# A change to a kernel

A Trainium2 kernel in raw Bass. Each change is traced through the code before it is run; then its result is given, and at the end why.

## The inputs

From the reference program:

~~~python
kernel_name = 'mk_prb_d2_jaxref_r8_4517a7'
~~~

The reference program's inputs, by name, type and shape:

~~~text
L0_attn_h: float32 [16, 256, 128]
L0_attn_Wqvk: float32 [128, 384]
L0_attn_Wo: float32 [128, 128]
L0_ffn_router_w: float32 [8, 128]
L0_ffn_router_b: float32 [8]
L0_ffn_W: float32 [8, 128, 256]
L0_ffn_V: float32 [8, 128, 256]
L0_ffn_W_out: float32 [8, 256, 128]
L1_attn_Wq: float32 [8, 16, 16]
L1_attn_Wk: float32 [8, 16, 16]
L1_attn_Wv: float32 [8, 16, 16]
L1_attn_W1: float32 [128, 128]
L1_attn_W2: float32 [128, 128]
L1_attn_gn_w: float32 [128]
L1_attn_gn_b: float32 [128]
L1_ffn_Wr: float32 [128, 8]
L1_ffn_br: float32 [8]
L1_ffn_W1: float32 [8, 128, 512]
L1_ffn_b1: float32 [8, 512]
L1_ffn_W2: float32 [8, 512, 128]
L1_ffn_b2: float32 [8, 128]
~~~

## The kernel

This version passes the check below. Parts that the changes do not touch are left out, as marked.

~~~python
from contextlib import ExitStack
import concourse.bass as bass
from concourse import mybir
F32 = mybir.dt.float32
F32R = mybir.dt.float32r
BF16 = mybir.dt.bfloat16
U32 = mybir.dt.uint32
ALU = mybir.AluOpType
ACT = mybir.ActivationFunctionType
AX = mybir.AxisListType
ds = bass.ds
P = 128
B, S, D = 16, 256, 128
N = B * S
NT = N // P
TB = S // P
# ... lines 17 to 27 left out
GH = 4
# ... lines 29 to 36 left out
BLK = 512
NB = N // BLK
TPB = BLK // P
LN0 = 4
PROJ1 = 2 * P + E
UNITS = E * FC
AHEAD = 3
def build(nc, a, out):
    ctx = ExitStack()
    with ctx:
        def sb(name, shape, dt=F32, where=ctx):
            return where.enter_context(nc.sbuf_tensor(name, shape, dt))
        def sem(name):
            return ctx.enter_context(nc.semaphore(name))
        def dram(name, shape, dt=F32):
            return nc.dram_tensor(name, shape, dt, kind="Internal").ap()
        q_parts = dram("q_parts", [B, 3, P, S], BF16)
        k_parts = dram("k_parts", [B, 3, 3, P, S], BF16)
# ... lines 55 to 66 left out
        before = sb("before", [P, P], BF16)
# ... lines 68 to 70 left out
        std = sb("std", [P, NT])
        rstd = sb("rstd", [P, NT])
        w1_raw = sb("w1_raw", [P, 2 * P + PROJ1])
        w1_qk = [sb(f"w1_qk_{i}", [P, 2 * P]) for i in ("hi", "lo")]
        w1_p = [sb(f"w1_p_{i}", [P, PROJ1]) for i in ("hi", "lo")]
        w2_a = sb("w2_a", [P, D])
        gn_w = sb("gn_w", [P, D])
        gn_b = sb("gn_b", [P, D])
# ... lines 79 to 84 stand in the diff
        era = ExitStack()
# ... lines 86 to 88 left out
        w_q = sb("w_q", [P, P], where=era)
        w_k = sb("w_k", [P, P], where=era)
# ... lines 91 to 123 left out
        with ExitStack() as part:
            tables = sb("tables", [P, 3, P], where=part)
# ... lines 126 to 143 stand in the diff
        gT = sb("gT", [P, 2 * P], where=era)
        with ExitStack() as part:
            logits1 = sb("logits1", [P, NT, E], where=part)
            gam = sb("gam", [P, 2, S], where=part)
            v1 = sb("v1", [P, NT, H1, HD1], where=part)
# ... lines 149 to 162 stand in the diff
                k1_st = sb("k1_st", [P, PAIRS, H1, S], BF16, where=sub)
                sc = sb("sc", [P, 2, 3, 512], where=sub)
                o1_ring = sb("o1_ring", [P, 2, S], where=sub)
                v1_ring = sb("v1_ring", [P, 2, TB, H1, HD1], where=sub)
                ret = sb("ret", [P, 4, TB, D], where=sub)
# ... lines 168 to 188 left out
        ps = ctx.enter_context(nc.psum_tensor("ps", [P, 8, 512], F32))
        x_in = [sem(f"x_in{c}") for c in range(LN0)]
        w_in, late_in = sem("w_in"), sem("late_in")
        zeroed = sem("zeroed")
        consts_ready = sem("consts_ready")
# ... lines 194 to 196 left out
        std_ready = sem("std_ready")
        rstd_ready = sem("rstd_ready")
        xn_ready = sem("xn_ready")
# ... lines 200 to 213 stand in the diff
        st_done, exp_done, pv_done, o_evac = sem("st_done"), sem("exp_done"), sem("pv_done"), sem("o_evac")
# ... lines 215 to 223 left out
        gathered = [sem(f"gathered{u}") for u in range(2)]
# ... lines 225 to 235 stand in the diff
            sem(n) for n in ("s1_done", "masked", "copied", "v1_here", "pv1_done", "o1_evac", "turned1", "ret_put"))
# ... lines 237 to 243 left out
        h_mm, f_done, f_hi, y_mm, yv, summed, acc_turned, x2_done = (
# ... lines 245 to 253 stand in the diff
        def plus(g, k): return g[0], g[1] + k
        def at(g, size): return g[1] % size
        def known(g): return isinstance(g[0], int)
        def run_slots(eng, total, slot, middle=None, peel=1, tail=0):
            for n in range(peel * RING):
# ... lines 259 to 280 left out
        def run_blocks(eng, body):
            body(0)
            with eng.Fori(1, NB - 1) as j:
                body(j)
            body(NB - 1)
        def r32(ap):
            return ap.bitcast(F32R)
# ... lines 288 to 305 stand in the diff
        ps_r1 = ps[:, 7, 0:S]
        ps_zt = ps[:, 7, S:2 * S]
# ... lines 308 to 315 stand in the diff
        ps_o = ps[:, 6, 0:S]
        ps_at = ps[:, 6, S:2 * S]
        ps_m = ps[0:2 * GH, 7, 0:P]
        q_rows = q_parts.rearrange("b i (d a h) t -> b (i d) a (h t)", d=HD0, a=2)
        k_rows = k_parts.rearrange("b j i (d a h) t -> b (j i d) a (h t)", d=HD0, a=2)
        @block.sync
        def _(sp):
            per = NT // LN0
            for c in range(LN0):
                sp.dma_start(x[:, c * per:(c + 1) * per, :], a["h"][:, c * per:(c + 1) * per, :]).then_inc(x_in[c], 16)
            for dst, name in ((tables[:, :, :], "tables"), (rank_e[:, :, :], "rank_e"), (w_o[:, :], "w_o"),
                              (w1_raw[:, :], "w1_raw"), (upto[:, :], "upto"), (w2_a[:, :], "w2_a"), (gn_w[:, :], "gn_w"),
# ... lines 328 to 338 stand in the diff
            sp.dma_start(w_dn[:, :, :, :], a["w_dn"]).then_inc(late_in, 16)
            with sp.Fori(1, B // 2) as ii:
# ... lines 341 to 348 stand in the diff
                    if st is q_st:
                        src = src.unsqueeze(0).broadcast_to([3, 3 * HD0, 2 * GH * S])
                    sp.dma_start(st[0:R0, r, :, :].rearrange("p h t -> p (h t)"), src).then_inc(stack_in[r], 16)
# ... lines 352 to 361 left out
            def bring_back(b, u):
# ... lines 363 to 366 left out
                sp.dma_start(den[:, :], o_heads[ds(b, 1), :, HD0, :].rearrange("o h (a t) -> (o h) a t", t=S * H0 // P)).then_inc(den_in, 16)
                sp.dma_start(wv_ring[:, u, :], o_heads[ds(b, 1), :, 0:HD0, :].rearrange("o h d t -> (o h) d t")).then_inc(wv_in[u], 16)
# ... lines 369 to 401 left out
            keep_inverse(B - 1)
# ... lines 403 to 422 stand in the diff
            def load_sequence(b, r):
                src, rows = q1_rows[ds(b, 1)].rearrange("o r c -> (o r) c"), 3 * HD1
                sp.dma_start(q1_st[0:2 * rows, r, :, :].rearrange("p h t -> p (h t)"),
                             src.unsqueeze(0).broadcast_to([2, rows, H1 * S])).then_inc(stack1_in[r], 16)
                sp.dma_start(q1_st[2 * rows:R1, r, :, :].rearrange("p h t -> p (h t)"), src[0:R1 - 2 * rows]).then_inc(stack1_in[r], 16)
# ... lines 428 to 440 left out
            def load_raw(name, e, u):
                sp.dma_start(w_raw[:, u, :], a[name][:, ds(e, 1), :].rearrange("p o f -> p (o f)")).then_inc(raw_in[u], 16)
# ... lines 443 to 456 left out
            def store(j):
                sp.wait_ge(x2_done, j + 1)
                sp.dma_start(out[ds(j * BLK, BLK)].rearrange("(t p) d -> p t d", p=P), x[:, ds(j * TPB, TPB), :]).then_inc(out_done, 16)
# ... lines 460 to 479 left out
# ... lines 480 to 493 stand in the diff
# ... lines 494 to 498 left out
            def keep_xn(b, u):
# ... lines 500 to 513 stand in the diff
            def put_values(b, u):
                for t in range(TB):
                    last = nc.gpsimd.tensor_copy(v_ring[:, u, t, :, 0:HD0],
                                                 v_all[:, ds(b * TB + t, 1), :, :].rearrange("p o h d -> p (o h) d"))
# ... lines 518 to 537 left out
            pool.wait_ge(xn_kept, B)
            scatter(0)
            for b in range(B - 1):
# ... lines 541 to 554 left out
# ... lines 555 to 563 stand in the diff
            run_pairs(pool, last_parts)
            def values(b, u):
                nc.gpsimd.tensor_copy(v1_ring[:, u, :, :, :], v1[:, ds(b * TB, TB), :, :]).then_inc(v1_here, 1)
# ... lines 567 to 575 stand in the diff
                if more(b, 2):
                    pool.wait_ge(pv1_done, b * 2 + 2)
                    values(b + 2, u % 2)
                if more(b, -1) and (not isinstance(b, int) or b >= 1):
                    pool.wait_ge(z_a, b)
                    tiles = z[:, 1 - u % 2, :, :]
                    nc.gpsimd.tensor_tensor(tiles, tiles, gn_w[:, :].unsqueeze(1).broadcast_to([P, TB, D]), ALU.mult).then_inc(z_b, 1)
                    pool.wait_ge(z_b, b)
                    nc.gpsimd.tensor_tensor(tiles, tiles, sg[:, ds((b - 1) * TB, TB), :], ALU.add).then_inc(z_done, 1)
                if u % 2 == 0 and more(b, 0):
                    e = b // 2 if isinstance(b, int) else halves[0] * 2 + u // 2
                    pool.wait_ge(w1_hi, e + 1)
                    nc.gpsimd.tensor_tensor(r32(w1_l[:, ds(e, 1), :].rearrange("p o f -> p (o f)")), w_raw[:, u // 2, :],
                                            w1_h[:, ds(e, 1), :].rearrange("p o f -> p (o f)"), ALU.subtract).then_inc(w1_lo, 1)
            halves = [0]
# ... lines 591 to 612 left out
            def body(j):
                for m in range(1, UNITS, 2):
# ... lines 615 to 620 left out
                    nc.gpsimd.tensor_tensor(r32(f_l[:, m % 4, :]), f[:, m % 4, :], f_h[:, m % 4, :], ALU.subtract).then_inc(f_lo[1], 1)
# ... lines 622 to 629 left out
        def _(act):
            for dst, name in ((ident[:, :], "ident"), (w_q[:, :], "w_q"), (w_k[:, :], "w_k"), (w_vr[:, :], "w_vr"), (rb0[:, :], "rb0")):
                act.dma_start(dst, a[name]).then_inc(w_in, 16)
            def deviation(c):
                act.wait_ge(var_ready, c + 1)
                tiles = slice(c * NT // LN0, (c + 1) * NT // LN0)
                nc.scalar.activation(std[:, tiles], var[:, tiles], ACT.Sqrt).then_inc(std_ready, 1)
            def turn_x(b, u):
                act.wait_ge(tr_done, b + 1)
                act.wait_ge(v_mm, b + 1)
                nc.scalar.activation(xT[:, u, :], ps_t(u), ACT.Copy).then_inc(xT_done, 1)
# ... lines 641 to 656 stand in the diff
                return b // 2 if isinstance(b, int) else pair[0]
            pair = [0]
            deviation(0)
            turn_x(0, 0)
            for b in range(LN0):
# ... lines 662 to 668 left out
            def negate_max(g):
# ... lines 670 to 672 left out
                nc.scalar.activation(m_neg[:, at(g, 4), :], ps_m, ACT.Copy, scale=-1.0).then_inc(mneg_done, 1)
            def put_attention(b, u):
                act.wait_ge(wo_mm, b + 1)
                if not isinstance(b, int) or b >= 2:
                    act.wait_ge(x_attn, b - 1)
                nc.scalar.activation(at_ring[:, u, :, :].rearrange("p t c -> p (t c)"), ps_at, ACT.Copy).then_inc(at_put, 1)
            def evacuate(g):
                act.wait_ge(pv_done, num(g) + 1)
# ... lines 681 to 686 stand in the diff
# ... lines 687 to 697 left out
            def middle():
                for c in range(SLOTS // 512):
                    act.wait_ge(xgt_mm, c + 1)
                    nc.scalar.activation(xgT[:, c * 512:(c + 1) * 512], ps[:, c, :], ACT.Copy).then_inc(xgt_put, 1)
# ... lines 702 to 720 left out
            act.wait_ge(var_ready, LN0 + 1)
            nc.scalar.activation(std[:, :], var[:, :], ACT.Sqrt).then_inc(std_ready, 1)
# ... lines 723 to 756 stand in the diff
                if past(g, 8):
                    act.wait_ge(z_a, div(g, 2) - 3)
                nc.scalar.activation(ret[:, g[1] // 2 % 4, :, g[1] % 2 * GH * HD1:(g[1] % 2 + 1) * GH * HD1]
                                     .rearrange("p t (h d) -> p t h d", h=GH),
                                     heads, ACT.Copy)
# ... lines 762 to 766 left out
            def evacuate1(g):
                act.wait_ge(pv1_done, num(g) + 1)
                if past(g, 2):
# ... lines 770 to 779 stand in the diff
# ... lines 780 to 785 left out
                if within(g, G1):
# ... lines 787 to 789 left out
                    nc.scalar.activation(sc[:, u, 2, :], ps_sc(u, 2), ACT.Copy).then_inc(copied, 1)
# ... lines 791 to 793 left out
                if b is not None:
# ... lines 795 to 797 left out
                    nc.scalar.activation(at1_ring[:, half_ring(g, 8), :, :].rearrange("p t c -> p (t c)"), ps_at1, ACT.Copy).then_inc(at_put, 1)
# ... lines 799 to 818 left out
            def body(j):
                for m in range(UNITS):
# ... lines 821 to 825 left out
                    nc.scalar.activation(f[:, m % 4, :], ps[:, m % 4, :], ACT.Relu, bias=b1[:, m:m + 1]).then_inc(f_done, 1)
            run_blocks(act, body)
        @block.vector
        def _(dve):
# ... lines 830 to 839 left out
            def scale_of(c):
                tiles = slice(c * NT // LN0, (c + 1) * NT // LN0)
                dve.wait_ge(std_ready, c + 1)
                nc.vector.reciprocal(rstd[:, tiles], std[:, tiles]).then_inc(rstd_ready, 1)
                dve.wait_ge(rstd_ready, c + 1)
            def normalise0(b, u):
                for v in range(TB):
# ... lines 847 to 864 stand in the diff
                if isinstance(b, int) and b == LN0 - 1:
# ... lines 866 to 877 stand in the diff
                instruction.then_inc(routed, 1)
                dve.wait_ge(routed, step[0])
            by_expert = [P, NT, E]
            dve.wait_ge(lg_put, B + CREDIT)
# ... lines 882 to 894 left out
            nc.vector.tensor_tensor(r_s[:, 0, 0, :], r_s[:, 3, 0, :], r_s[:, 2, 0, :], ALU.subtract).then_inc(pick_d, 1)
# ... lines 896 to 1018 left out
            dve.wait_ge(std_ready, LN0 + 1)
            nc.vector.reciprocal(rstd[:, :], std[:, :]).then_inc(rstd_ready, 1)
            dve.wait_ge(rstd_ready, LN0 + 1)
            def normalise(b, u):
                for v in range(TB):
                    t = b * TB + v
                    nc.vector.tensor_scalar(xn1_ring[:, u, v, :], x[:, ds(t, 1), :].rearrange("p o c -> p (o c)"),
# ... lines 1026 to 1059 stand in the diff
                    dve.wait_ge(s1_done, num(g) + 1)
                    if past(g, 2):
                        dve.wait_ge(pv1_done, num(g) - 1)
                    nc.vector.tensor_tensor(sc[:, u, 0:2, :].rearrange("p c (h t) -> p (c h) t", h=GH),
                                            ps[:, 3 * u:3 * u + 2, :].rearrange("p c (h t) -> p (c h) t", h=GH),
                                            upto[:, :].unsqueeze(1).broadcast_to([P, 2 * GH, P]), ALU.mult).then_inc(masked, 1)
# ... lines 1066 to 1073 left out
                if b is not None:
# ... lines 1075 to 1080 left out
                    nc.vector.tensor_tensor(z[:, v, :, :].rearrange("p t (h d) -> p t h d", h=H1),
                                            ret[:, (g[1] - 5) // 2 % 4, :, :].rearrange("p t (h d) -> p t h d", h=H1),
                                            rs1[:, v, :, :].unsqueeze(3).broadcast_to([P, TB, H1, HD1]), ALU.mult).then_inc(z_a, 1)
                b, v = due(g, 8), half_ring(g, 8)
                if b is not None:
                    dve.wait_ge(at_put, B + b + 1)
                    tiles = x[:, ds(b * TB, TB), :]
                    nc.vector.tensor_tensor(tiles, tiles, at1_ring[:, v, :, :], ALU.add).then_inc(x_attn, 1)
                if known(g) and num(g) < E:
# ... lines 1090 to 1096 stand in the diff
            dve.wait_ge(pick_e, 2)
            then(nc.vector.tensor_reduce(p1_s[:, 1, :], p1_x[:, 1, :, :], AX.X, ALU.add))
            then(nc.vector.reciprocal(p1_s[:, 2, :], p1_s[:, 1, :]))
            then(nc.vector.tensor_tensor(p1[:, :, :], p1_x[:, 1, :, :], p1_s[:, 2, :].unsqueeze(2).broadcast_to(by_expert), ALU.mult))
# ... lines 1101 to 1106 left out
            def keep_experts():
# ... lines 1108 to 1112 left out
                nc.vector.tensor_tensor(gates[:, :, :], up_to, p1[:, :, :], ALU.mult).then_inc(gates_done, 1)
            run_slots(dve, G1, slot, tail=TAIL1)
            def split_weights(e):
                dve.wait_ge(raw_in[e % 2], E // 2 * 16 + e // 2 * 16 + 16)
                nc.vector.tensor_copy(r32(w2_h[:, e, :]), w_raw[:, e % 2, :]).then_inc(w2_hi, 1)
# ... lines 1118 to 1137 left out
            def body(j):
                for m in range(UNITS):
# ... lines 1140 to 1145 left out
                    nc.vector.tensor_copy(r32(f_h[:, m % 4, :]), f[:, m % 4, :]).then_inc(f_hi, 1)
                    if m % 2 == 0:
                        dve.wait_ge(f_hi, n + 1)
                        nc.vector.tensor_tensor(r32(f_l[:, m % 4, :]), f[:, m % 4, :], f_h[:, m % 4, :], ALU.subtract).then_inc(f_lo[0], 1)
# ... lines 1150 to 1160 left out
        def _(pe):
            def transposes0(b, u):
                pe.wait_ge(xn_ready, (b + 1) * TB)
                for t in range(TB):
                    last = nc.tensor.transpose(ps_t(u)[:, t * P:(t + 1) * P], xn_ring[:, u, t, :], ident[:, :])
# ... lines 1166 to 1175 stand in the diff
                last.then_inc(v_mm, 1)
                if more(b, 2):
                    transposes0(b + 2, u)
            pe.wait_ge(w_in, 5 * 16)
# ... lines 1180 to 1186 stand in the diff
                                        start=True, stop=True)
# ... lines 1188 to 1309 left out
            def transposes(b, u):
                pe.wait_ge(xn_ready, (B + b + 1) * TB)
                pe.wait_ge(xl_put, b + 1)
                for t in range(TB):
                    last = nc.tensor.transpose(ps_t1(u)[:, t * P:(t + 1) * P], xn1_ring[:, u, t, :], ident[:, :])
                last.then_inc(tr_done, 1)
            def three(dst, lhs, rhs):
                for k, (i, j) in enumerate(((0, 0), (1, 0), (0, 1))):
                    last = nc.tensor.matmul(dst, r32(lhs[i]), r32(rhs[j]), start=(k == 0), stop=(k == 2))
# ... lines 1319 to 1334 stand in the diff
                products(b, u)
                if more(b, 2):
                    transposes(b + 2, u)
            run_pairs(pe, step)
# ... lines 1339 to 1366 left out
            def turn1(g):
                pe.wait_ge(o1_evac, num(g) + 1)
                if past(g, 1):
                    pe.wait_ge(ret_put, num(g))
# ... lines 1371 to 1377 stand in the diff
                b = due(g, 8)
# ... lines 1379 to 1414 left out
            def hidden(j, m):
                if m >= UNITS:
                    j, m = j + 1, m - UNITS
                n, (e, c) = j * UNITS + m, divmod(m, FC)
# ... lines 1419 to 1425 stand in the diff
                    if known_block(j) == 0:
# ... lines 1427 to 1468 left out
def prepare(inputs, np):
# ... lines 1470 to 1478 left out
    gam = np.stack([np.tile(gamma[:, None] ** k, (HD1, 1)) for k in (place[None, :], -place[None, :])], axis=1)
# ... lines 1480 to 1514 left out
~~~

## The check

Each version is built for the chip and then run in the instruction-level simulator with its race detector on. The run must end, and the outputs must be finite and agree with the reference within bounds. A version can fail by a data race, a semaphore race, a deadlock, NaN or inf, wrong values, a read of memory that it has not written, or a refusal by the build. The simulator fills memory that was never written with NaN and refuses most reads of bytes that still belong to an earlier tile. The race detector takes semaphore waits and drains, with what follows from them, as order. Queue order serves between TensorE's matmuls and transposes, except in the row-tile case below; on another engine it does not order a compute instruction's write after an earlier compute instruction's read, whatever the distance. It also counts as data races, when nothing orders them, two engines on one PSUM bank and 32-partition quadrant, reads included; two matmuls from different row tiles of one tiling mode into one bank and quadrant; and two Pool instructions in which different Q7 cores both read or both write the same 16 partitions, the cores being counted from each operand's start partition. A wait on an engine's compute instruction covers its earlier compute instructions. Most reads of SBUF or PSUM bytes last written under another tensor's name are refused, padding included.

## Change 1, to the kernel above

~~~diff
--- before.py
+++ after.py
@@ -79,6 +79,7 @@
         rb1 = sb("rb1", [P, E])
         rank_e = sb("rank_e", [P, 2, E])
         eps = sb("eps", [P, 1])
+        warm = sb("warm", [P, 1])
         rb1_s = sb("rb1_s", [P, H1])
         gates = sb("gates", [P, NT, E])
         pick_p = sb("pick_p", [P, 2, NT])
@@ -126,18 +127,15 @@
             stats = sb("stats", [P, NT, 6], where=part)
             xn_ring = sb("xn_ring", [P, 2, TB, D], where=part)
             xT = sb("xT", [P, 2, S], where=part)
-            qp = sb("qp", [P, 2, 3, S], BF16, where=part)
-            kp = sb("kp", [P, 2, 3, S], BF16, where=part)
-            q_rest = sb("q_rest", [P, 2, S], where=part)
-            k_rest = sb("k_rest", [P, 2, S], where=part)
+            qk_p = sb("qk_p", [P, 2, 2, 3, S], BF16, where=part)
+            qk_rest = sb("qk_rest", [P, 2, 2, S], where=part)
         with ExitStack() as part:
             o_ring = sb("o_ring", [P, 4, S], where=part)
             probs = sb("probs", [P, 2, 3, 512], where=part)
             stats1 = sb("stats1", [P, NT, 6], where=part)
         era.close()
         era = ExitStack()
-        xh = sb("xh", [P, N], where=era)
-        xl = sb("xl", [P, N], where=era)
+        x_hl = sb("x_hl", [P, 2, N], where=era)
         w1_h = sb("w1_h", [P, E, FH1], where=era)
         w1_l = sb("w1_l", [P, E, FH1], where=era)
         w_raw = sb("w_raw", [P, 2, FH1], where=era)
@@ -149,14 +147,10 @@
             sg = sb("sg", [P, NT, D], where=part)
             with ExitStack() as sub:
                 xn1_ring = sb("xn1_ring", [P, 2, TB, D], where=sub)
-                xr_h = sb("xr_h", [P, 2, S], where=sub)
-                xr_l = sb("xr_l", [P, 2, S], where=sub)
-                q1_s = sb("q1_s", [P, 2, S], where=sub)
-                k1_s = sb("k1_s", [P, 2, S], where=sub)
-                q1_rest = sb("q1_rest", [P, 2, S], where=sub)
-                k1_rest = sb("k1_rest", [P, 2, S], where=sub)
-                q1_p = sb("q1_p", [P, 2, 3, S], BF16, where=sub)
-                k1_p = sb("k1_p", [P, 2, 3, S], BF16, where=sub)
+                xr = sb("xr", [P, 2, 2, S], where=sub)
+                qk1_s = sb("qk1_s", [P, 2, 2, S], where=sub)
+                qk1_rest = sb("qk1_rest", [P, 2, 2, S], where=sub)
+                qk1_p = sb("qk1_p", [P, 2, 2, 3, S], BF16, where=sub)
                 sig1 = sb("sig1", [P, 2, TB, D], where=sub)
             with ExitStack() as sub:
                 q1_st = sb("q1_st", [P, PAIRS, H1, S], BF16, where=sub)
@@ -200,14 +194,10 @@
         xn_kept = sem("xn_kept")
         tr_done = sem("tr_done")
         xT_done = sem("xT_done")
-        q_mm, k_mm, v_mm = sem("q_mm"), sem("k_mm"), sem("v_mm")
-        q_hi, k_hi = sem("q_hi"), sem("k_hi")
-        q_res, k_res = sem("q_res"), sem("k_res")
-        q_mid, k_mid = sem("q_mid"), sem("k_mid")
-        q_lo, k_lo = sem("q_lo"), sem("k_lo")
+        v_mm = sem("v_mm")
+        qk_mm, qk_hi, qk_res, qk_mid, qk_lo = (sem(n) for n in ("qk_mm", "qk_hi", "qk_res", "qk_mid", "qk_lo"))
         v_put, lg_put = sem("v_put"), sem("lg_put")
-        q_stored = [sem(f"q_stored{u}") for u in range(2)]
-        k_stored = [sem(f"k_stored{u}") for u in range(2)]
+        qk_stored = [sem(f"qk_stored{u}") for u in range(2)]
         stack_in = [sem(f"stack_in{r}") for r in range(PAIRS)]
         s_done, max_done, mtr_done, mneg_done = sem("s_done"), sem("max_done"), sem("mtr_done"), sem("mneg_done")
         mrow_in = [sem(f"mrow_in{r}") for r in range(4)]
@@ -225,11 +215,10 @@
         x1_half = sem("x1_half")
         xh_put, xl_put = sem("xh_put"), sem("xl_put")
         x_kept = [sem(f"x_kept{u}") for u in range(2)]
-        q1_mm, k1_mm, p1_mm, q1_scaled, k1_scaled = (sem(n) for n in ("q1_mm", "k1_mm", "p1_mm", "q1_scaled", "k1_scaled"))
-        q1_hi, k1_hi, q1_res, k1_res, q1_mid, k1_mid, q1_lo, k1_lo = (
-            sem(n) for n in ("q1_hi", "k1_hi", "q1_res", "k1_res", "q1_mid", "k1_mid", "q1_lo", "k1_lo"))
-        q1_stored = [sem(f"q1_stored{u}") for u in range(2)]
-        k1_stored = [sem(f"k1_stored{u}") for u in range(2)]
+        p1_mm = sem("p1_mm")
+        qk1_mm, qk1_scaled, qk1_hi, qk1_res, qk1_mid, qk1_lo = (
+            sem(n) for n in ("qk1_mm", "qk1_scaled", "qk1_hi", "qk1_res", "qk1_mid", "qk1_lo"))
+        qk1_stored = [sem(f"qk1_stored{u}") for u in range(2)]
         v1_put, sg_put, lg1_put, sg_done = (sem(n) for n in ("v1_put", "sg_put", "lg1_put", "sg_done"))
         stack1_in = [sem(f"stack1_in{r}") for r in range(PAIRS)]
         s1_done, masked, copied, v1_here, pv1_done, o1_evac, turned1, ret_put = (
@@ -245,9 +234,7 @@
             sem(n) for n in ("h_mm", "f_done", "f_hi", "y_mm", "yv", "summed", "acc_turned", "x2_done"))
         f_lo = [sem("f_lo_even"), sem("f_lo_odd")]
         CREDIT = 2
-        credits = [q_res, k_res, q_lo, k_lo, v_mm, lg_put,
-                   xl_put, q1_scaled, k1_scaled, p1_mm, q1_res, k1_res, q1_lo, k1_lo, sg_done]
-        singles = [lg1_put]
+        credits = [qk_res, qk_lo, v_mm, lg_put, xl_put, qk1_scaled, qk1_res, qk1_lo, p1_mm, lg1_put, sg_done]
         block = ctx.enter_context(nc.Block())
         def num(g): return g[0] * RING + g[1]
         def div(g, by): return g[0] * (RING // by) + g[1] // by
@@ -288,18 +275,17 @@
         def run_pairs(eng, step, peel=0):
             for b in range(peel):
                 step(b, b % 2)
-            with eng.Fori(peel // 2, B // 2 - 1) as ii:
+            with eng.Fori(peel // 2, B // 2 - 2) as ii:
                 for u in range(2):
                     step(ii * 2 + u, u)
-            for u in range(2):
-                step(B - 2 + u, u)
+            for b in range(B - 4, B):
+                step(b, b % 2)
         def more(b, k):
             return not isinstance(b, int) or b + k < B
         def ps_t1(u): return ps[:, u, 0:S]
-        def ps_q1(u): return ps[:, 2 + u, 0:S]
-        def ps_k1(u): return ps[:, 4 + u, 0:S]
-        def ps_p1(t): return ps[:, 6 + t, 0:PROJ1]
-        p1_both = ps[:, 6:8, 0:PROJ1]
+        def ps_qk1(u): return ps[:, 2 + u, :]
+        def ps_p1(u, t): return ps[:, 4 + 2 * u + t, 0:PROJ1]
+        def p1_both(u): return ps[:, 4 + 2 * u:6 + 2 * u, 0:PROJ1]
         def ps_sc(u, c): return ps[:, 3 * u + c, :]
         ps_o1 = ps[:, 6, 0:S]
         ps_at1 = ps[:, 6, S:2 * S]
@@ -308,8 +294,7 @@
         TAIL1 = 7
         GATES = G1 - 5
         def ps_t(u): return ps[:, 4 * u, 0:S]
-        def ps_q(u): return ps[:, 4 * u + 1, 0:S]
-        def ps_k(u): return ps[:, 4 * u + 2, 0:S]
+        def ps_qk(u): return ps[:, 4 * u + 1, :]
         def ps_v(u): return ps[:, 4 * u + 3, 0:TB * (D + E)].rearrange("p (t c) -> p t c", t=TB)
         def ps_s(c): return ps[:, c, :]
         def ps_st(c): return ps[:, 3 + c, :]
@@ -328,11 +313,10 @@
                               (gn_b[:, :], "gn_b"), (rb1[:, :], "rb1")):
                 sp.dma_start(dst, a[name]).then_inc(late_in, 16)
             def keep_parts(b, u):
-                sp.wait_ge(q_lo, b + 1 + CREDIT)
-                sp.dma_start(q_parts[ds(b, 1)].rearrange("o i p t -> p (o i) t"), qp[:, u, :, :]).then_inc(q_stored[u], 16)
-                sp.wait_ge(k_lo, b + 1 + CREDIT)
+                sp.wait_ge(qk_lo, b + 1 + CREDIT)
+                sp.dma_start(q_parts[ds(b, 1)].rearrange("o i p t -> p (o i) t"), qk_p[:, u, 0, :, :]).then_inc(qk_stored[u], 16)
                 for i in range(3):
-                    sp.dma_start(k_parts[ds(b, 1), :, i].rearrange("o j p t -> p (o j) t"), kp[:, u, :, :]).then_inc(k_stored[u], 16)
+                    sp.dma_start(k_parts[ds(b, 1), :, i].rearrange("o j p t -> p (o j) t"), qk_p[:, u, 1, :, :]).then_inc(qk_stored[u], 16)
             keep_parts(0, 0)
             keep_parts(1, 1)
             sp.dma_start(w_up[:, :, :, :], a["w_up"]).then_inc(late_in, 16)
@@ -341,8 +325,7 @@
                 for u in range(2):
                     keep_parts(ii * 2 + u, u)
             for u in range(2):
-                sp.wait_ge(q_stored[u], 16 * (B // 2 + 1))
-                sp.wait_ge(k_stored[u], 48 * (B // 2 + 1))
+                sp.wait_ge(qk_stored[u], 64 * (B // 2 + 1))
             def load_pair(b, half, r):
                 for st, rows in ((q_st, q_rows), (k_st, k_rows)):
                     src = rows[ds(b, 1), :, half, :].rearrange("o r c -> (o r) c")
@@ -403,20 +386,21 @@
             spread_inverse(B - 1, 1)
             sp.wait_ge(x1_done, 8)
             sp.dma_start(gam[:, :, :], a["gam"]).then_inc(late_in, 16)
+            def keep_x(b, u):
+                sp.wait_ge(xl_put, b + 1 + CREDIT)
+                sp.dma_start(x_hl[:, :, ds(b * S, S)], xr[:, u, :, :]).then_inc(x_kept[u], 16)
             def keep_parts1(b, u):
-                sp.wait_ge(xl_put, b + 1 + CREDIT)
-                for src, dst in ((xr_h, xh), (xr_l, xl)):
-                    sp.dma_start(dst[:, ds(b * S, S)], src[:, u, :]).then_inc(x_kept[u], 16)
-                sp.wait_ge(q1_lo, b + 1 + CREDIT)
-                sp.dma_start(q_parts[ds(b, 1)].rearrange("o i p t -> p (o i) t"), q1_p[:, u, :, :]).then_inc(q1_stored[u], 16)
-                sp.wait_ge(k1_lo, b + 1 + CREDIT)
+                if more(b, 1):
+                    keep_x(b + 1, 1 - u)
+                sp.wait_ge(qk1_lo, b + 1 + CREDIT)
+                sp.dma_start(q_parts[ds(b, 1)].rearrange("o i p t -> p (o i) t"), qk1_p[:, u, 0, :, :]).then_inc(qk1_stored[u], 16)
                 for i, parts in enumerate((3, 3, 2)):
-                    sp.dma_start(k_parts[ds(b, 1), 0:parts, i].rearrange("o j p t -> p (o j) t"), k1_p[:, u, 0:parts, :]).then_inc(k1_stored[u], 16)
+                    sp.dma_start(k_parts[ds(b, 1), 0:parts, i].rearrange("o j p t -> p (o j) t"), qk1_p[:, u, 1, 0:parts, :]).then_inc(qk1_stored[u], 16)
+            keep_x(0, 0)
             run_pairs(sp, keep_parts1)
             for u in range(2):
-                sp.wait_ge(q1_stored[u], 16 * (B // 2 + 1))
-                sp.wait_ge(k1_stored[u], 48 * (B // 2 + 1))
-                sp.wait_ge(x_kept[u], 32 * (B // 2 + 1))
+                sp.wait_ge(qk1_stored[u], 64 * (B // 2 + 1))
+                sp.wait_ge(x_kept[u], 16 * (B // 2 + 1))
             sp.wait_ge(sg_done, B + CREDIT)
             q1_rows = q_parts.rearrange("b i (d h) t -> b (i d) (h t)", d=HD1)
             k1_rows = k_parts.rearrange("b j i (d h) t -> b (j i d) (h t)", d=HD1)
@@ -480,14 +464,10 @@
         def _(pool):
             for s in credits:
                 pool.sem_inc(s, CREDIT)
-            for s in singles:
-                pool.sem_inc(s, 1)
             for u in range(2):
-                pool.sem_inc(q_stored[u], 16)
-                pool.sem_inc(k_stored[u], 48)
-                pool.sem_inc(q1_stored[u], 16)
-                pool.sem_inc(k1_stored[u], 48)
-                pool.sem_inc(x_kept[u], 32)
+                pool.sem_inc(qk_stored[u], 64)
+                pool.sem_inc(qk1_stored[u], 64)
+                pool.sem_inc(x_kept[u], 16)
             nc.gpsimd.memset(v_ring[:, :, :, :, :], 1.0).then_inc(zeroed, 1)
             nc.gpsimd.memset(ones_h[:, :], 1.0).then_inc(zeroed, 1)
             nc.gpsimd.memset(zero[:, :], 0.0).then_inc(zeroed, 1)
@@ -500,14 +480,10 @@
                 pool.wait_ge(xn_ready, (b + 1) * TB)
                 nc.gpsimd.tensor_copy(xn[:, ds(b * TB, TB), :], xn_ring[:, u, :, :]).then_inc(xn_kept, 1)
             keep_xn(0, 0)
-            def last_parts0(b, u):
+            def keep_next(b, u):
                 if more(b, 1):
                     keep_xn(b + 1, 1 - u)
-                pool.wait_ge(q_mid, b + 1)
-                nc.gpsimd.tensor_tensor(qp[:, u, 2, :], q_rest[:, u, :], qp[:, u, 1, :], ALU.subtract).then_inc(q_lo, 1)
-                pool.wait_ge(k_mid, b + 1)
-                nc.gpsimd.tensor_tensor(kp[:, u, 2, :], k_rest[:, u, :], kp[:, u, 1, :], ALU.subtract).then_inc(k_lo, 1)
-            run_pairs(pool, last_parts0)
+            run_pairs(pool, keep_next)
             pool.dma_start(x_slots.rearrange("(c p) d -> p c d", p=P),
                            zero[:, :].unsqueeze(1).broadcast_to([P, SLOTS // P, D])).then_inc(scattered, 16)
             pool.dma_start(y_slots[SLOTS:SLOTS + P], zero[:, :]).then_inc(scattered, 16)
@@ -555,9 +531,8 @@
                 if 8 <= b < 15:
                     gather(b - 7)
             def last_parts(b, u):
-                for mid, lo, rest, part in ((q1_mid, q1_lo, q1_rest, q1_p), (k1_mid, k1_lo, k1_rest, k1_p)):
-                    pool.wait_ge(mid, b + 1)
-                    nc.gpsimd.tensor_tensor(part[:, u, 2, :], rest[:, u, :], part[:, u, 1, :], ALU.subtract).then_inc(lo, 1)
+                pool.wait_ge(qk1_mid, b + 1)
+                nc.gpsimd.tensor_tensor(qk1_p[:, u, :, 2, :], qk1_rest[:, u, :, :], qk1_p[:, u, :, 1, :], ALU.subtract).then_inc(qk1_lo, 1)
                 pool.wait_ge(sg_put, b + 1)
                 nc.gpsimd.tensor_tensor(sg[:, ds(b * TB, TB), :], sg[:, ds(b * TB, TB), :],
                                         gn_b[:, :].unsqueeze(1).broadcast_to([P, TB, D]), ALU.add).then_inc(sg_done, 1)
@@ -567,9 +542,8 @@
             pool.wait_ge(v1_put, 2 * B)
             pool.wait_ge(sg_done, B + CREDIT)
             for u in range(2):
-                pool.wait_ge(q1_stored[u], 16 * (B // 2 + 1))
-                pool.wait_ge(k1_stored[u], 48 * (B // 2 + 1))
-                pool.wait_ge(x_kept[u], 32 * (B // 2 + 1))
+                pool.wait_ge(qk1_stored[u], 64 * (B // 2 + 1))
+                pool.wait_ge(x_kept[u], 16 * (B // 2 + 1))
             for u in range(2):
                 values(u, u)
             def step(b, u):
@@ -641,16 +615,14 @@
             def parts0(b, u):
                 if more(b, 1):
                     turn_x(b + 1, 1 - u)
-                for mm, hi, bank, part, stored, n in ((q_mm, q_hi, ps_q, qp, q_stored, 16), (k_mm, k_hi, ps_k, kp, k_stored, 48)):
-                    act.wait_ge(mm, b + 1)
-                    act.wait_ge(stored[u], pair_of(b, u) * n + n)
-                    nc.scalar.activation(part[:, u, 0, :], bank(u), ACT.Copy).then_inc(hi, 1)
+                act.wait_ge(qk_mm, b + 1)
+                act.wait_ge(qk_stored[u], pair_of(b, u) * 64 + 64)
+                nc.scalar.activation(qk_p[:, u, :, 0, :], ps_qk(u).rearrange("p (c t) -> p c t", c=2), ACT.Copy).then_inc(qk_hi, 1)
                 act.wait_ge(v_mm, b + 1 + CREDIT)
                 nc.scalar.activation(v_all[:, ds(b * TB, TB), :, :].rearrange("p t h d -> p t (h d)"),
                                      ps_v(u)[:, :, 0:D], ACT.Copy).then_inc(v_put, 1)
-                for res, mid, rest, part in ((q_res, q_mid, q_rest, qp), (k_res, k_mid, k_rest, kp)):
-                    act.wait_ge(res, b + 1 + CREDIT)
-                    nc.scalar.activation(part[:, u, 1, :], rest[:, u, :], ACT.Copy).then_inc(mid, 1)
+                act.wait_ge(qk_res, b + 1 + CREDIT)
+                nc.scalar.activation(qk_p[:, u, :, 1, :], qk_rest[:, u, :, :], ACT.Copy).then_inc(qk_mid, 1)
                 if isinstance(b, int) and b + 1 < LN0:
                     deviation(b + 1)
             def pair_of(b, u):
@@ -681,6 +653,8 @@
                 if past(g, 4):
                     act.wait_ge(o_moved[at(g, 4)], div(g, 4) * 16)
                 nc.scalar.activation(o_ring[:, at(g, 4), :], ps_o, ACT.Copy).then_inc(o_evac, 1)
+            act.wait_ge(xn_kept, B)
+            act.wait_ge(qk_lo, B + CREDIT)
             for n in range(2):
                 negate_max((0, n))
             def slot(g, late=False):
@@ -723,34 +697,32 @@
             def high_x(b, u):
                 act.wait_ge(tr_done, B + b + 1)
                 act.wait_ge(p1_mm, b + 1)
-                act.wait_ge(x_kept[u], half_of(b, u) * 32 + 32)
-                nc.scalar.activation(r32(xr_h[:, u, :]), ps_t1(u), ACT.Copy).then_inc(xh_put, 1)
-            def half_of(b, u):
-                return b // 2 if isinstance(b, int) else halves[0] + (1 if u == 0 and halves[1] else 0)
-            halves = [0, False]
-            def parts(b, u, ii):
+                act.wait_ge(x_kept[u], pair_of(b, u) * 16 + 16)
+                nc.scalar.activation(r32(xr[:, u, 0, :]), ps_t1(u), ACT.Copy).then_inc(xh_put, 1)
+            def parts(b, u):
                 if more(b, 1):
-                    halves[:] = [ii, u == 1]
+                    pair[0] += u
                     high_x(b + 1, 1 - u)
-                for scaled, hi, src, part, stored, n in ((q1_scaled, q1_hi, q1_s, q1_p, q1_stored, 16),
-                                                         (k1_scaled, k1_hi, k1_s, k1_p, k1_stored, 48)):
-                    act.wait_ge(scaled, b + 1 + CREDIT)
-                    act.wait_ge(stored[u], ii * n + n)
-                    nc.scalar.activation(part[:, u, 0, :], src[:, u, :], ACT.Copy).then_inc(hi, 1)
+                    pair[0] -= u
+                act.wait_ge(qk1_scaled, b + 1 + CREDIT)
+                act.wait_ge(qk1_stored[u], pair_of(b, u) * 64 + 64)
+                nc.scalar.activation(qk1_p[:, u, :, 0, :], qk1_s[:, u, :, :], ACT.Copy).then_inc(qk1_hi, 1)
                 act.wait_ge(p1_mm, b + 1 + CREDIT)
                 act.wait_ge(sg_done, b + 1)
-                nc.scalar.activation(sig1[:, u, :, :], p1_both[:, :, D:2 * D], ACT.Sigmoid).then_inc(v1_put, 1)
-                nc.scalar.activation(v1[:, ds(b * TB, TB), :, :].rearrange("p t h d -> p t (h d)"), p1_both[:, :, 0:D], ACT.Copy)\
+                nc.scalar.activation(sig1[:, u, :, :], p1_both(u)[:, :, D:2 * D], ACT.Sigmoid).then_inc(v1_put, 1)
+                nc.scalar.activation(v1[:, ds(b * TB, TB), :, :].rearrange("p t h d -> p t (h d)"), p1_both(u)[:, :, 0:D], ACT.Copy)\
                     .then_inc(v1_put, 1)
-                for res, mid, rest, part in ((q1_res, q1_mid, q1_rest, q1_p), (k1_res, k1_mid, k1_rest, k1_p)):
-                    act.wait_ge(res, b + 1 + CREDIT)
-                    nc.scalar.activation(part[:, u, 1, :], rest[:, u, :], ACT.Copy).then_inc(mid, 1)
+                act.wait_ge(qk1_res, b + 1 + CREDIT)
+                nc.scalar.activation(qk1_p[:, u, :, 1, :], qk1_rest[:, u, :, :], ACT.Copy).then_inc(qk1_mid, 1)
+            act.wait_ge(std_ready, LN0 + 1)
+            nc.scalar.activation(warm[:, :], std[:, 0:1], ACT.Sigmoid)
             high_x(0, 0)
             with act.Fori(0, B // 2 - 1) as ii:
+                pair[0] = ii
                 for u in range(2):
-                    parts(ii * 2 + u, u, ii)
+                    parts(ii * 2 + u, u)
             for u in range(2):
-                parts(B - 2 + u, u, B // 2 - 1)
+                parts(B - 2 + u, u)
             def put_heads(g):
                 heads = ps_r1.rearrange("p (t h r) -> p t h r", t=TB, h=GH)[:, :, :, 0:HD1]
                 act.wait_ge(turned1, num(g) + 1)
@@ -770,10 +742,9 @@
                     act.wait_ge(turned1, num(g) - 1)
                 nc.scalar.activation(o1_ring[:, at(g, 2), :], ps_o1, ACT.Copy).then_inc(o1_evac, 1)
             for u in range(2):
-                act.wait_ge(q1_stored[u], 16 * (B // 2 + 1))
-                act.wait_ge(k1_stored[u], 48 * (B // 2 + 1))
-                act.wait_ge(x_kept[u], 32 * (B // 2 + 1))
-            act.wait_ge(lg1_put, B + 1)
+                act.wait_ge(qk1_stored[u], 64 * (B // 2 + 1))
+                act.wait_ge(x_kept[u], 16 * (B // 2 + 1))
+            act.wait_ge(lg1_put, B + CREDIT)
             def slot(g, late=False):
                 u = at(g, 2)
                 b = due(g, 5)
@@ -847,18 +818,23 @@
                     t = b * TB + v
                     nc.vector.tensor_scalar(xn_ring[:, u, v, :], x[:, ds(t, 1), :].rearrange("p o c -> p (o c)"),
                                             moments[:, ds(t, 1), 0], rstd[:, ds(t, 1)], ALU.subtract, ALU.mult).then_inc(xn_ready, 1)
+            def low0(b, u):
+                dve.wait_ge(qk_mid, b + 1)
+                nc.vector.tensor_tensor(qk_p[:, u, :, 2, :], qk_rest[:, u, :, :], qk_p[:, u, :, 1, :], ALU.subtract).then_inc(qk_lo, 1)
             def parts0(b, u):
-                if more(b, 2):
-                    dve.wait_ge(tr_done, b + 1)
-                    dve.wait_ge(xn_kept, b + 1)
-                    normalise0(b + 2, u)
-                for hi, lo, part, rest, bank, res in ((q_hi, q_lo, qp, q_rest, ps_q, q_res), (k_hi, k_lo, kp, k_rest, ps_k, k_res)):
-                    dve.wait_ge(hi, b + 1)
-                    dve.wait_ge(lo, b + 1)
-                    nc.vector.tensor_tensor(rest[:, u, :], bank(u), part[:, u, 0, :], ALU.subtract).then_inc(res, 1)
+                dve.wait_ge(qk_hi, b + 1)
+                dve.wait_ge(qk_lo, b + 1)
+                nc.vector.tensor_tensor(qk_rest[:, u, :, :], ps_qk(u).rearrange("p (c t) -> p c t", c=2), qk_p[:, u, :, 0, :], ALU.subtract)\
+                    .then_inc(qk_res, 1)
                 dve.wait_ge(v_put, b + 1)
                 nc.vector.tensor_tensor(logits0[:, ds(b * TB, TB), :], ps_v(u)[:, :, D:D + E],
                                         rb0[:, :].unsqueeze(1).broadcast_to([P, TB, E]), ALU.add).then_inc(lg_put, 1)
+                if not isinstance(b, int) or b >= 1:
+                    low0(b - 1, 1 - u)
+                if more(b, 3):
+                    dve.wait_ge(tr_done, b + 2)
+                    dve.wait_ge(xn_kept, b + 2)
+                    normalise0(b + 3, 1 - u)
                 if isinstance(b, int) and b + 1 < LN0:
                     moments_of(b + 1)
                     scale_of(b + 1)
@@ -866,12 +842,17 @@
                     dve.wait_ge(late_in, 9 * 16)
                     for dst, src in ((ident_h, ident[:, :]), (mask_qk, tables[:, 0, :]), (mask_kq, tables[:, 1, :]), (before, tables[:, 2, :])):
                         nc.vector.tensor_copy(dst[:, :], src).then_inc(consts_ready, 1)
+                    nc.vector.memset(ps[:, 6, :], 0.0).then_inc(consts_ready, 1)
             moments_of(0)
             scale_of(0)
             normalise0(0, 0)
             normalise0(1, 1)
             dve.wait_ge(w_in, 5 * 16)
+            dve.wait_ge(tr_done, 1)
+            dve.wait_ge(xn_kept, 1)
+            normalise0(2, 0)
             run_pairs(dve, parts0, peel=LN0)
+            low0(B - 1, 1)
             step = [0]
             def then(instruction):
                 step[0] += 1
@@ -1026,34 +1007,33 @@
                                             moments[:, ds(t, 1), 0], rstd[:, ds(t, 1)], ALU.subtract, ALU.mult).then_inc(xn_ready, 1)
             def low_x(b, u):
                 dve.wait_ge(xh_put, b + 1)
-                nc.vector.tensor_tensor(r32(xr_l[:, u, :]), ps_t1(u), xr_h[:, u, :], ALU.subtract).then_inc(xl_put, 1)
+                nc.vector.tensor_tensor(r32(xr[:, u, 1, :]), ps_t1(u), xr[:, u, 0, :], ALU.subtract).then_inc(xl_put, 1)
             normalise(0, 0)
             normalise(1, 1)
+            dve.wait_ge(tr_done, B + 1)
+            normalise(2, 0)
             low_x(0, 0)
             dve.wait_ge(late_in, 12 * 16)
             def parts(b, u):
+                dve.wait_ge(qk1_mm, b + 1)
+                dve.wait_ge(qk1_res, b + 1)
+                nc.vector.tensor_tensor(qk1_s[:, u, :, :], ps_qk1(u).rearrange("p (c t) -> p c t", c=2), gam[:, :, :], ALU.mult).then_inc(qk1_scaled, 1)
                 if more(b, 1):
                     low_x(b + 1, 1 - u)
-                if more(b, 2):
-                    dve.wait_ge(tr_done, B + b + 1)
-                    normalise(b + 2, u)
-                for mm, res, src, bank, scaled, c in ((q1_mm, q1_res, q1_s, ps_q1, q1_scaled, 0), (k1_mm, k1_res, k1_s, ps_k1, k1_scaled, 1)):
-                    dve.wait_ge(mm, b + 1)
-                    dve.wait_ge(res, b + 1)
-                    nc.vector.tensor_tensor(src[:, u, :], bank(u), gam[:, c, :], ALU.mult).then_inc(scaled, 1)
-                for hi, lo, src, part, rest, res in ((q1_hi, q1_lo, q1_s, q1_p, q1_rest, q1_res), (k1_hi, k1_lo, k1_s, k1_p, k1_rest, k1_res)):
-                    dve.wait_ge(hi, b + 1)
-                    dve.wait_ge(lo, b + 1)
-                    nc.vector.tensor_tensor(rest[:, u, :], src[:, u, :], part[:, u, 0, :], ALU.subtract).then_inc(res, 1)
+                dve.wait_ge(qk1_hi, b + 1)
+                dve.wait_ge(qk1_lo, b + 1)
+                nc.vector.tensor_tensor(qk1_rest[:, u, :, :], qk1_s[:, u, :, :], qk1_p[:, u, :, 0, :], ALU.subtract).then_inc(qk1_res, 1)
                 dve.wait_ge(v1_put, 2 * b + 2)
-                nc.vector.tensor_tensor(sg[:, ds(b * TB, TB), :], p1_both[:, :, D:2 * D], sig1[:, u, :, :], ALU.mult).then_inc(sg_put, 1)
-                nc.vector.tensor_tensor(logits1[:, ds(b * TB, TB), :], p1_both[:, :, 2 * D:PROJ1],
+                nc.vector.tensor_tensor(sg[:, ds(b * TB, TB), :], p1_both(u)[:, :, D:2 * D], sig1[:, u, :, :], ALU.mult).then_inc(sg_put, 1)
+                nc.vector.tensor_tensor(logits1[:, ds(b * TB, TB), :], p1_both(u)[:, :, 2 * D:PROJ1],
                                         rb1[:, :].unsqueeze(1).broadcast_to([P, TB, E]), ALU.add).then_inc(lg1_put, 1)
+                if more(b, 3):
+                    dve.wait_ge(tr_done, B + b + 2)
+                    normalise(b + 3, 1 - u)
             run_pairs(dve, parts)
             for u in range(2):
-                dve.wait_ge(q1_stored[u], 16 * (B // 2 + 1))
-                dve.wait_ge(k1_stored[u], 48 * (B // 2 + 1))
-                dve.wait_ge(x_kept[u], 32 * (B // 2 + 1))
+                dve.wait_ge(qk1_stored[u], 64 * (B // 2 + 1))
+                dve.wait_ge(x_kept[u], 16 * (B // 2 + 1))
             def slot(g, late=False):
                 u = at(g, 2)
                 if within(g, G1):
@@ -1090,7 +1070,7 @@
                     compare(num(g))
                 if known(g) and num(g) == GATES - 3:
                     keep_experts()
-            dve.wait_ge(lg1_put, B + 1)
+            dve.wait_ge(lg1_put, B + CREDIT)
             then(nc.vector.tensor_reduce(p1_s[:, 0, :], logits1[:, :, :], AX.X, ALU.max))
             nc.vector.tensor_tensor(p1_x[:, 0, :, :], logits1[:, :, :], p1_s[:, 0, :].unsqueeze(2).broadcast_to(by_expert), ALU.subtract)\
                 .then_inc(pick_d, 1)
@@ -1166,10 +1146,10 @@
                 last.then_inc(tr_done, 1)
             def products0(b, u):
                 pe.wait_ge(xT_done, b + 1)
-                pe.wait_ge(q_res, b + 1)
-                nc.tensor.matmul(ps_q(u), w_q[:, :], xT[:, u, :], start=True, stop=True).then_inc(q_mm, 1)
-                pe.wait_ge(k_res, b + 1)
-                nc.tensor.matmul(ps_k(u), w_k[:, :], xT[:, u, :], start=True, stop=True).then_inc(k_mm, 1)
+                pe.wait_ge(qk_res, b + 1)
+                for c, w in enumerate((w_q, w_k)):
+                    last = nc.tensor.matmul(ps_qk(u)[:, c * S:(c + 1) * S], w[:, :], xT[:, u, :], start=True, stop=True)
+                last.then_inc(qk_mm, 1)
                 pe.wait_ge(lg_put, b + 1)
                 for t in range(TB):
                     last = nc.tensor.matmul(ps_v(u)[:, t, :], xT[:, u, t * P:(t + 1) * P], w_vr[:, :], start=True, stop=True)
@@ -1180,7 +1160,7 @@
             transposes0(0, 0)
             transposes0(1, 1)
             run_pairs(pe, products0)
-            pe.wait_ge(consts_ready, 4)
+            pe.wait_ge(consts_ready, 5)
             pe.wait_ge(counted, 1)
             for n, lhs in enumerate((before, ones_h)):
                 last = nc.tensor.matmul(ps[:, 0, n * NT * E:(n + 1) * NT * E], lhs[:, :], chosen[:, :, :].rearrange("p t e -> p (t e)"),
@@ -1319,16 +1299,16 @@
                 return last
             def products(b, u):
                 pe.wait_ge(xl_put, b + 1 + CREDIT)
-                rhs = (xr_h[:, u, :], xr_l[:, u, :])
-                pe.wait_ge(q1_scaled, b + 1)
-                three(ps_q1(u), [w[:, 0:P] for w in w1_qk], rhs).then_inc(q1_mm, 1)
-                pe.wait_ge(k1_scaled, b + 1)
-                three(ps_k1(u), [w[:, P:2 * P] for w in w1_qk], rhs).then_inc(k1_mm, 1)
+                rhs = [xr[:, u, i, :] for i in range(2)]
+                pe.wait_ge(qk1_scaled, b + 1)
+                for c in range(2):
+                    last = three(ps_qk1(u)[:, c * S:(c + 1) * S], [w[:, c * P:(c + 1) * P] for w in w1_qk], rhs)
+                last.then_inc(qk1_mm, 1)
                 pe.wait_ge(lg1_put, b + 1)
                 for t in range(TB):
-                    last = three(ps_p1(t), [x_[:, t * P:(t + 1) * P] for x_ in rhs], [w[:, :] for w in w1_p])
+                    last = three(ps_p1(u, t), [x_[:, t * P:(t + 1) * P] for x_ in rhs], [w[:, :] for w in w1_p])
                 last.then_inc(p1_mm, 1)
-            pe.wait_ge(consts_ready, 6)
+            pe.wait_ge(consts_ready, 7)
             transposes(0, 0)
             transposes(1, 1)
             def step(b, u):
@@ -1371,7 +1351,7 @@
                 for t in range(TB):
                     last = nc.tensor.transpose(ps_r1[:, t * P:(t + 1) * P], o1_ring[:, at(g, 2), t * P:(t + 1) * P], ident[:, :])
                 last.then_inc(turned1, 1)
-            pe.wait_ge(lg1_put, B + 1)
+            pe.wait_ge(lg1_put, B + CREDIT)
             def slot(g, late=False):
                 if within(g, G1):
                     scores1(g)
@@ -1419,7 +1399,7 @@
                 if known_block(j) != 0 or m >= 4:
                     pe.wait_ge(f_done, n - 3)
                 three(ps[:, m % 4, :], [w[:, e, c * P:(c + 1) * P] for w in (w1_h, w1_l)],
-                      [x_[:, ds(j * BLK, BLK)] for x_ in (xh, xl)]).then_inc(h_mm, 1)
+                      [x_hl[:, i, ds(j * BLK, BLK)] for i in range(2)]).then_inc(h_mm, 1)
             def output(j, m):
                 n, (e, c) = j * UNITS + m, divmod(m, FC)
                 if c == 0:
~~~

### Trace

**1. The diff, hunk by hunk.**
- `warm` [P,1] is added.
- `qp`/`kp` become `qk_p`, and `q_rest`/`k_rest` become `qk_rest`. `xh`/`xl` become `x_hl`. The stage-1 rings are merged into `xr`, `qk1_s`, `qk1_rest` and `qk1_p`.
- The q and k semaphores merge. `qk_stored[u]` and `qk1_stored[u]` count 64 per sequence, `x_kept[u]` counts 16, and `lg1_put` moves from one credit to two.
- `run_pairs` loops to B//2-2 and then runs b=12..15 unrolled.
- PSUM, stage 0: t in banks 0/4, qk in 1/5, v in 3/7. Stage 1: t in 0/1, qk in 2/3, p1 in 4,5 / 6,7.
- SP: merged keeps, with `keep_x` one sequence ahead.
- Pool: the stage-0 low parts leave, and stage 1 has one subtract.
- ACT: merged copies, two new waits before `negate_max`, a `warm` activation, and `pair` in place of `halves`.
- DVE: `low0`, normalise three ahead, and a memset of bank 6. PE: merged products and `consts_ready` waits of 5 and 7.

**2. Loop ranges.** B=16. `Fori(0, 6)` covers b=0..11, then 12..15 follow. With peel=4 the ranges are 0..3, `Fori(2, 6)` for 4..11, then 12..15. In the loop `more(b,3)` is always true, and the largest b+3 is 14. Static b=12 gives 15, and b=13 stops. Nothing exceeds 15, which the old bound (b up to 13, so 16) would not have guaranteed.

**3. Stage-0 normalise.** A chunk has 8 tiles, which is 4 sequences. `normalise0(2,0)` uses chunk 0 and waits `tr_done` 1 and `xn_kept` 1, the two readers of slot 0. At b=1 sequence 4 needs chunk 1, scaled at the end of b=0. At b=5 sequence 8 needs chunk 2, scaled at b=1. Slot 1-u held sequence b+1; `tr_done` b+2 and `xn_kept` b+2 cover its PE and Pool readers.

**4. Can those waits block?** Transposes of b+1 follow products of b-1 on PE. Those need `xT_done` b, `qk_res` b (real b-2) and `lg_put` b (real b-2), all issued earlier. Pool's `keep_xn(b+1)` needs `xn_ready` (b+2)*TB, which comes from a normalise done at DVE step b-2. `scale_of(b+1)` waits for ACT's `deviation(b+1)`, and ACT reaches it after `qk_mid`(b), which needs `qk_res`(b), already issued. No cycle.

**5. `low0` on DVE.** At step b the rest write waits `qk_lo` b+1, meaning b-1 real increments, `low0(0..b-2)`. `low0(b-2)` was issued in step b-1, so it is met; at b=0 and 1 the credits serve. `low0` reads `qk_rest` written by the same engine. VectorE's DRAIN does not make that safe per the Trainium skill's VectorE page, but `qk_mid` follows ACT's wait on `qk_res`, so a semaphore chain exists. Part 2's earlier DMA reader is covered because ACT waited `qk_stored[u]` before this sequence's hi copy. `low0(15,1)` follows the loop, giving 18 = B+CREDIT.

**6. Merged stored semaphore.** Credit 64. Each sequence posts 16 + 3*16 = 64. For b=2, ACT waits 1*64+64=128, the credit plus all four DMAs of b=0. The DMAs of b+2 cannot start before that wait passes, so in-flight DMAs of two sequences never share a count. The final value is 576 = 64*9.

**7. PSUM in stage 0.** Two `start=True` matmuls share bank 4u+1 in disjoint columns. The PSUM page says the second clears bits, not data, and neither group accumulates further. `qk_mm` sits on the second; matmuls complete in order. ACT reads, then DVE after `qk_hi`, and PE returns after `qk_res`. Does the bank 6 memset collide? Stage 0 now uses 0,1,3,4,5,7, so bank 6 has no other user. PE waits `consts_ready` 5, so it comes before attention's `ps_o`. It replaces the initial bytes that `ps_k(1)` left there. Bank 2 also loses its early writer; its later user `ps_s(2)` is written in left-out lines.

**8. Waits removed from Pool.** `q_mid`/`k_mid` also implied all ACT `v_put` copies before `put_values`. The call site and its waits are in lines 518 to 537, left out. `xn_kept` B is still waited before `scatter(0)`. Nothing printed shows an unguarded read.

**9. Overlay after stage 0.** `tables` through `qk_rest` take 1536+768+2048+2048+6144+4096 = 16640 bytes. The next part takes 4096+12288+768. ACT writes `o_ring` and `probs` over `xn_ring`, `xT`, `qk_p` and `qk_rest`. Pool's reads are covered by the new `xn_kept` wait, DVE's by `qk_lo` B+CREDIT, and the DMA reads by SP's stored waits ahead of the stack loads that scores need. `stats1` meets only the tail of `qk_rest`, whose ACT reads DVE already waited for.

**10. Stage-1 x path.** `high_x(b+1)` waits `p1_mm` b+2, so products b-1 have left that `xr` slot, and `x_kept`. In the loop at ii=6, u=1, `pair[0]` becomes 7 and the wait is 7*16+16=128, credit plus sequences 0,2,..,12. The static `high_x(15)` gives the same 128, from 1,3,..,13. In the tail `pair[0]` is unused, as b is an integer. SP issues `keep_x(b+1)` on `xl_put` b+4, the low write itself. One DMA moves both halves, 16 each; the end is 144.

**11. Stage-1 DVE order.** Scaled now precedes `low_x(b+1)`. It waits for `qk1_mm`, and products b need `xl_put` b+3, `low_x(b)`, issued one step earlier (b=0 in the prologue). The `qk1_s` overwrite waits `qk1_res` b+1, the rest of b-2, which followed ACT's hi. The rest write waits `qk1_lo` b+1, Pool's subtract of b-2. `normalise(b+3)` waits `tr_done` B+b+2, transposes of b+1, which follow products b-1. They close.

**12. p1 double banks.** Products b write 4+2u and 5+2u after `lg1_put` b+1, which with two credits is DVE's last read at b-2, after ACT's reads via `v1_put`. In `ps_qk1` the first three-matmul group ends before the second starts, so the cleared bits harm nothing. All three printed end waits became B+CREDIT = 18. The banks used here have other readers only on ACT and DVE, whose `high_x` and `low_x` come later in their streams.

**13. `consts_ready` and `warm`.** One added increment turns 4 into 5 and 6 into 7 in the printed waits; others would be in left-out lines. `warm` waits `std_ready` LN0+1 for ACT's own write of `std`, writes 4 bytes per partition, and nothing reads it.

**14. Operands.** Each merged DVE instruction has one PSUM input; Pool's have none. The patterns are [P,2,256] with a stepped middle dim inside the partition. The x DMA keeps partitions in dim 0. `x_hl` is read through `three`, with `r32` as before.

**15. Weighing.** No printed line gives a fault. The riskiest new access is `low0`'s read of `qk_rest` and write of `qk_p` part 2 on DVE, closed by `dve.wait_ge(qk_mid, b + 1)`. What remains are unseen waits on Pool after stage 0 and on bank 2. The forecast is that it passes.

Verdict before the run: it passes the check (chance of passing: 77 in 100).

### Result

The version passed the check.

## Why change 1 passed

A near version read memory that it had not written, or went out of bounds:

~~~text
RuntimeError: Attempt to read data for psum tensor ps (id: 1) accessed memory that's partially uninitialized
~~~

From that version to this one:

~~~diff
--- before.py
+++ after.py
@@ -843,4 +843,5 @@
                     for dst, src in ((ident_h, ident[:, :]), (mask_qk, tables[:, 0, :]), (mask_kq, tables[:, 1, :]), (before, tables[:, 2, :])):
                         nc.vector.tensor_copy(dst[:, :], src).then_inc(consts_ready, 1)
+                    nc.vector.memset(ps[:, 6, :], 0.0).then_inc(consts_ready, 1)
             moments_of(0)
             scale_of(0)
@@ -1160,5 +1161,5 @@
             transposes0(1, 1)
             run_pairs(pe, products0)
-            pe.wait_ge(consts_ready, 4)
+            pe.wait_ge(consts_ready, 5)
             pe.wait_ge(counted, 1)
             for n, lhs in enumerate((before, ones_h)):
@@ -1308,5 +1309,5 @@
                     last = three(ps_p1(u, t), [x_[:, t * P:(t + 1) * P] for x_ in rhs], [w[:, :] for w in w1_p])
                 last.then_inc(p1_mm, 1)
-            pe.wait_ge(consts_ready, 6)
+            pe.wait_ge(consts_ready, 7)
             transposes(0, 0)
             transposes(1, 1)
~~~

The change moves q and k into one bank, `ps_qk(u)`, banks 1 and 5. That removes `ps_k(1)`, whose full 128-partition matmuls used to fill bank 6, columns 0 to 255, before attention. `ps_o = ps[:, 6, 0:S]` lies on exactly those bytes, and ACT copies it whole: `nc.scalar.activation(o_ring[:, at(g, 4), :], ps_o, ACT.Copy)`.

Without the memset the run stopped on a read of `ps` that was "partially uninitialized". The message names no bank or instruction. The copy of `ps_o` is the likely reader, with value matmuls that fill only part of the 128 partitions; their lines are left out. In the earlier kernel the leftover k products of `ps_k(1)` would have hidden this.

Here `nc.vector.memset(ps[:, 6, :], 0.0)` writes every partition and column of the bank. Its increment is the fifth on `consts_ready`, and PE passes `pe.wait_ge(consts_ready, 5)` after stage 0 and before any attention product, so the zeros cannot race with or overwrite results. Stage 0 touches only banks 0, 1, 3, 4, 5 and 7, so the memset meets no other engine in bank 6.

The rule that decides is the checker's: memory never written must as a rule not be read by a copy such as ACT's of `ps_o`. The message confirms it for PSUM.

On a chip. No chip run of this version is shown, and a pass in the simulator leaves that open.

The trace in hindsight. The forecast was right. Step 7 decided it: it asked who else uses bank 6, tied the memset to "the initial bytes that `ps_k(1)` left there", and closed the order with the wait for 5. It did not name the copy of `ps_o` as the reader that needs those bytes. Step 14 is false where it gives each merged DVE instruction one PSUM input: `low0` and the `qk1_rest` subtract read only SBUF, so the count is at most one, which is still legal. Step 7 on bank 2 and step 8 on Pool's lost waits rested on left-out lines, as did step 9 where it has ACT write `probs`. The clean run settles these doubts for the simulator only.

To carry over. When PSUM outputs are repacked and a bank loses its early writer, check whether a later whole-tile read of that bank relied on the old bytes in places its own matmuls do not fill, and whether a full write ordered before those matmuls replaces them.
